# First full version: group-norm statistics, equivariant 15-term mixing and blockwise direct-plus-transposed streaming in raw Bass

A Trainium2 kernel in raw Bass, reviewed for correctness before it was run.

## The reference

~~~python
import numpy as np
import jax
import jax.numpy as jnp
def _softmax(x, axis=-1):
    return jax.nn.softmax(x, axis=axis)
def _gelu(x):
    return jax.nn.gelu(x, approximate=True)
def _silu(x):
    return jax.nn.silu(x)
def _sigmoid(x):
    return jax.nn.sigmoid(x)
def _layernorm(x, axis=-1, eps=1e-5):
    m = jnp.mean(x, axis=axis, keepdims=True)
    v = jnp.var(x, axis=axis, keepdims=True)
    return (x - m) / jnp.sqrt(v + eps)
def _scatter_add(tgt, idx, src, axis=0):
    return tgt.at[idx].add(src)
def _segment_sum(src, seg, n):
    return jax.ops.segment_sum(src, seg, n)
kernel_name = 'mk_conv_preact_d1_conv_nchw16_83440a'
def setup_inputs(seed: int = 0):
    np.random.seed(seed)
    _w = jnp.asarray
    def _rec_inputs():
        import jax
        import jax.numpy as jnp
        _gk = jax.random.key(seed)
        x = -7.109e-05 + 0.9999 * jax.random.normal(jax.random.fold_in(_gk, 1), (1, 16, 2048, 2048), jnp.float32)
        return x
    x = _rec_inputs()
    def _L0_conv_setup():
        import jax, jax.numpy as jnp
        import numpy as np
        N = 2048
        IN_DIM = 16
        OUT_DIM = 16
        def _set_partitions(items):
            if not items:
                yield []
                return
            first, rest = (items[0], items[1:])
            for part in _set_partitions(rest):
                for i in range(len(part)):
                    yield (part[:i] + [part[i] + [first]] + part[i + 1:])
                yield ([[first]] + part)
        def _partitions():
            items = [('i', 0), ('i', 1), ('o', 0), ('o', 1)]
            parts = []
            for p in _set_partitions(items):
                blocks = []
                for blk in p:
                    iset = sorted((d for t, d in blk if t == 'i'))
                    oset = sorted((d for t, d in blk if t == 'o'))
                    blocks.append((iset, oset))
                parts.append(blocks)
            return parts
        PARTITIONS = _partitions()
        def _basis_apply(X, W, blocks, eye_n, ones_n):
            blk_letters = 'ijkl'
            in_sub = [''] * 2
            for bi, (iset, oset) in enumerate(blocks):
                for d in iset:
                    in_sub[d] = blk_letters[bi]
            subs = ['bc' + ''.join(in_sub)]
            ops = [X]
            fresh = iter('uvwxyz')
            out_letter = [''] * 2
            denom = 1.0
            for bi, (iset, oset) in enumerate(blocks):
                if not oset:
                    denom *= float(N)
                    continue
                if iset:
                    base = blk_letters[bi]
                else:
                    base = next(fresh)
                    subs.append(base)
                    ops.append(ones_n)
                out_letter[oset[0]] = base
                for od in oset[1:]:
                    l2 = next(fresh)
                    subs.append(base + l2)
                    ops.append(eye_n)
                    out_letter[od] = l2
            subs.append('co')
            ops.append(W)
            expr = ','.join(subs) + '->bo' + ''.join(out_letter)
            return jnp.einsum(expr, *ops) / denom
        key = jax.random.key(seed)
        k1, k2 = jax.random.split(key)
        stdv = 0.1 / np.sqrt(IN_DIM)
        X = jax.random.normal(k1, (1, IN_DIM, N, N), dtype=jnp.float32)
        weights = jax.random.uniform(k2, (len(PARTITIONS), IN_DIM, OUT_DIM), minval=-stdv, maxval=stdv, dtype=jnp.float32)
        bias = jnp.ones((len(PARTITIONS),), dtype=jnp.float32)
        return {'X': X, 'weights': weights, 'bias': bias}
    _L0_conv_all = _L0_conv_setup()
    _L0_conv_in = {k: v for k, v in _L0_conv_all.items() if k in ('weights', 'bias', )}
    del _L0_conv_all
    return {
        "x": x,
        "L0_conv_weights": _L0_conv_in["weights"],
        "L0_conv_bias": _L0_conv_in["bias"],
    }
def reference(x, L0_conv_weights, L0_conv_bias):
    import jax
    import jax.numpy as jnp
    def _L0_conv_ref(X, weights, bias):
        import jax, jax.numpy as jnp
        import numpy as np
        N = 2048
        IN_DIM = 16
        OUT_DIM = 16
        def _set_partitions(items):
            if not items:
                yield []
                return
            first, rest = (items[0], items[1:])
            for part in _set_partitions(rest):
                for i in range(len(part)):
                    yield (part[:i] + [part[i] + [first]] + part[i + 1:])
                yield ([[first]] + part)
        def _partitions():
            items = [('i', 0), ('i', 1), ('o', 0), ('o', 1)]
            parts = []
            for p in _set_partitions(items):
                blocks = []
                for blk in p:
                    iset = sorted((d for t, d in blk if t == 'i'))
                    oset = sorted((d for t, d in blk if t == 'o'))
                    blocks.append((iset, oset))
                parts.append(blocks)
            return parts
        PARTITIONS = _partitions()
        def _basis_apply(X, W, blocks, eye_n, ones_n):
            blk_letters = 'ijkl'
            in_sub = [''] * 2
            for bi, (iset, oset) in enumerate(blocks):
                for d in iset:
                    in_sub[d] = blk_letters[bi]
            subs = ['bc' + ''.join(in_sub)]
            ops = [X]
            fresh = iter('uvwxyz')
            out_letter = [''] * 2
            denom = 1.0
            for bi, (iset, oset) in enumerate(blocks):
                if not oset:
                    denom *= float(N)
                    continue
                if iset:
                    base = blk_letters[bi]
                else:
                    base = next(fresh)
                    subs.append(base)
                    ops.append(ones_n)
                out_letter[oset[0]] = base
                for od in oset[1:]:
                    l2 = next(fresh)
                    subs.append(base + l2)
                    ops.append(eye_n)
                    out_letter[od] = l2
            subs.append('co')
            ops.append(W)
            expr = ','.join(subs) + '->bo' + ''.join(out_letter)
            return jnp.einsum(expr, *ops) / denom
        eye_n = jnp.eye(N, dtype=X.dtype)
        ones_n = jnp.ones((N,), dtype=X.dtype)
        Y = None
        for i, blocks in enumerate(PARTITIONS):
            Yi = _basis_apply(X, weights[i], blocks, eye_n, ones_n)
            Y = Yi if Y is None else Y + Yi
        return Y + jnp.sum(bias)
    def _gn(v, G=8, eps=1e-5):
        B_, C_, H_, W_ = v.shape
        g = v.reshape(B_, G, C_ // G, H_, W_)
        m = jnp.mean(g, axis=(2, 3, 4), keepdims=True)
        s = jnp.var(g, axis=(2, 3, 4), keepdims=True)
        return ((g - m) / jnp.sqrt(s + eps)).reshape(v.shape)
    def _ln_c(v, eps=1e-6):
        m = jnp.mean(v, axis=1, keepdims=True)
        s = jnp.var(v, axis=1, keepdims=True)
        return (v - m) / jnp.sqrt(s + eps)
    def _ln_t(v, eps=1e-5):
        m = jnp.mean(v, axis=-1, keepdims=True)
        s = jnp.var(v, axis=-1, keepdims=True)
        return (v - m) / jnp.sqrt(s + eps)
    def _to_tokens(v):
        B_, C_, H_, W_ = v.shape
        return v.reshape(B_, C_, H_ * W_).transpose(0, 2, 1)
    def _from_tokens(t, like):
        B_, C_, H_, W_ = like.shape
        return t.transpose(0, 2, 1).reshape(B_, C_, H_, W_)
    x = x + _L0_conv_ref(_gn(x), L0_conv_weights, L0_conv_bias)
    return x
_drawn_inputs = setup_inputs
def setup_inputs(seed=0):
    import zlib
    import numpy as np
    out = dict(_drawn_inputs(seed))
    spreads = {'L0_conv_bias': (1.0, 0.2)}
    factors = {'L0_conv_weights': 6.774}
    for name, (base, spread) in spreads.items():
        noise = np.random.default_rng([zlib.crc32(name.encode()), seed]).standard_normal(out[name].shape)
        drawn = base * np.exp(spread * noise) if base else spread * noise
        out[name] = jnp.asarray(drawn.astype(out[name].dtype))
    for name, factor in factors.items():
        out[name] = (out[name] * factor).astype(out[name].dtype)
    return out
~~~

## The kernel

A first version; none has passed the check yet.

The kernel makes one pass over x on three engines to get group-norm statistics, row means and column means. It folds the normalisation and the fifteen basis weights into one mixing matrix, per-row and per-column tables, and a diagonal table. A second pass pairs each 256×256 block with its mirror block, transposes the mirror on the Vector engine, and mixes both with one 128×128 matmul per bank. It adds the tables during accumulation and evacuation, then stores both blocks. Hand-written semaphores keep loads, turns, matmuls, evacuation and stores overlapped.

~~~python
from contextlib import ExitStack
import numpy as np
import concourse.bass as bass
from concourse import mybir
from concourse.alu_op_type import AluOpType as ALU
F32 = mybir.dt.float32
BF16 = mybir.dt.bfloat16
ACT = mybir.ActivationFunctionType
AX_X = mybir.AxisListType.X
P = 128
C = 16
N = 2048
GROUPS = 8
EPS = 1e-5
BANK = 512
ROWS1 = P // C
TILES1 = N // ROWS1
RING1 = 8
PE_COLS = 3 * BANK
POOL_COLS = N - PE_COLS
Q = 4
H = C * Q
B = 256
NB = N // B
M_BLOCK = B // Q
M_UNIT = 8
UNIT = M_UNIT * B
UNITS = M_BLOCK // M_UNIT
PIECE = 2 * UNIT
PIECES = UNITS // 2
SB = B // 32
C8 = C // 2
BLOCKS = NB + NB * (NB - 1) // 2
DIAG_BLOCKS = NB
FREE = 2
SMALL_DMAS = 14 + 16 + 1
LEAD = 3
PIECE_DMAS = Q * 16
STRIP_DMAS = SB * 2 * 16
V_DIAG, V_ROW, V_COL, VP = 0, 32, 64, 96
W_DIRECT, W_TURNED = 8, 6
FEEDS = {
    "A": (5, 12, 7),
    "B": (9, 13, 10),
    "D": (0, 3, 1),
    "K": (11, 14, W_DIRECT),
    "K2": (None, None, W_TURNED),
    "DK": (2, 4, None),
}
SLOTS = list(FEEDS)
CONSTS = {"group": P, "ones": VP, "to_vectors": VP, "to_halves": P, "eye": P, "spread": P, "mask": Q, "mask8": ROWS1}
CONST_COLS = sum(CONSTS.values())
def constants():
    p = np.arange(P)
    c1 = p // ROWS1
    out = {k: np.zeros((P, n), np.float32) for k, n in CONSTS.items()}
    per = P // GROUPS
    out["group"][:] = (p[:, None] // per == p[None, :] // per) / per
    for c in range(C):
        mine = c1 == c
        out["ones"][mine, V_ROW + c] = 1.0
        out["ones"][mine, V_COL + c] = 1.0
        for base in (V_DIAG, V_ROW, V_COL):
            out["to_vectors"][c * ROWS1, base + c] = 1.0
        for half in range(2):
            out["to_halves"][c * ROWS1, half * H + c * Q:half * H + (c + 1) * Q] = 1.0
    out["eye"][p, p] = 1.0
    for part in range(3):
        for which in range(2):
            for o in range(C):
                row = 32 * part + C * which + o
                out["spread"][row, which * H + o * Q:which * H + (o + 1) * Q] = 1.0
    out["mask"][p, p % Q] = 1.0
    out["mask8"][p, p % ROWS1] = 1.0
    return np.concatenate([out[k] for k in CONSTS], 1)
def program(nc, x, weights, bias, consts, out):
    with ExitStack() as ctx:
        def sb(name, shape, dt=F32):
            return ctx.enter_context(nc.sbuf_tensor(name, shape, dt))
        def sem(name):
            return ctx.enter_context(nc.semaphore(name))
        turned_in = sb("turned_in", [P, SB * C8 * B])
        turned_out = sb("turned_out", [P, SB * C8 * B])
        mixed_in = sb("mixed_in", [P, 2, PIECE])
        result = sb("result", [P, 2 * PIECE + B])
        psum = ctx.enter_context(nc.psum_tensor("psum", [P, 8, BANK], F32))
        mix = sb("mix", [P, P])
        spread = sb("spread", [P, P], BF16)
        along = sb("along", [VP, N], BF16)
        per_row = sb("per_row", [P, N // Q])
        on_diag = sb("on_diag", [H, N // Q])
        along_now = sb("along_now", [VP, 2, B], BF16)
        per_row_now = sb("per_row_now", [P, 2, M_BLOCK])
        mask = sb("mask", [P, Q])
        small = sb("small", [P, 64])
        diag_add = sb("diag_add", [H, M_UNIT, Q])
        tiles = turned_out[:, :].rearrange("p (k n) -> p k n", k=RING1)
        vec = result[0:VP, 0:N]
        full = result[0:VP, N:2 * N]
        pool_sum = result[:, N:N + POOL_COLS]
        row_stats = result[:, N + 512:N + 1024].rearrange("p (t k) -> p t k", k=2)
        chunk_stats = result[:, N + 1024:N + 1024 + RING1 * 24].rearrange("p (k j f) -> p k j f", k=RING1, f=6)
        ring_stats = result[:, N + 1280:N + 1280 + 2 * RING1].rearrange("p (k f) -> p k f", f=2)
        work = result[:, 2 * N:3 * N]
        parts = work.bitcast(BF16)
        at = 3 * N
        const = {}
        for k, n in CONSTS.items():
            const[k] = result[:, at:at + n]
            at += n
        all_consts = result[:, 3 * N:at]
        def table(rows, n):
            nonlocal at
            at += n
            assert at <= 2 * PIECE + B
            return result[0:rows, at - n:at]
        row_mix = table(VP, Q * P).rearrange("p (q n) -> p q n", q=Q)
        diag_mix = table(VP, Q * H).rearrange("p (q n) -> p q n", q=Q)
        along_mix = table(VP, VP)
        const_mix = table(VP, P)
        const_diag_mix = table(VP, H)
        w_vec = table(VP, len(SLOTS) * C).rearrange("p (k o) -> p k o", o=C)
        w_lower = table(P, C)
        w_upper = table(P, C)
        ones_row = table(P, P)
        bias_col = table(P, 1)
        def col(n, rows=P, width=1, base=0):
            return small[base:base + rows, n:n + width]
        tile_loaded = [sem(f"tile_loaded{k}") for k in range(RING1)]
        rows_read, cols_read, pool_read = sem("rows_read"), sem("cols_read"), sem("pool_read")
        rows_merged, rows_kept = sem("rows_merged"), sem("rows_kept")
        consts_loaded, weights_loaded, diag_loaded = sem("consts_loaded"), sem("weights_loaded"), sem("diag_loaded")
        zeroed = sem("zeroed")
        dve_step = sem("dve_step")
        masked_means, vectors_summed, vectors_raw = sem("masked_means"), sem("vectors_summed"), sem("vectors_raw")
        mean_ready, mean_summed, spread_ready, var_summed = sem("mean_ready"), sem("mean_summed"), sem("spread_ready"), sem("var_summed")
        var_ready, std_ready, scale_ready, scale_moved = sem("var_ready"), sem("std_ready"), sem("scale_ready"), sem("scale_moved")
        vectors_ready, tables_summed, setup_done = sem("vectors_ready"), sem("tables_summed"), sem("setup_done")
        pool_started = sem("pool_started")
        turned_loaded = [sem(f"turned_loaded{k}") for k in range(2)]
        direct_loaded = [sem(f"direct_loaded{k}") for k in range(2)]
        turned_ready, mixed, evacuated, taken = sem("turned_ready"), sem("mixed"), sem("evacuated"), sem("taken")
        bias_ready, diag_masked = sem("bias_ready"), sem("diag_masked")
        direct_stored = [sem(f"direct_stored{k}") for k in range(2)]
        turned_stored = [sem(f"turned_stored{k}") for k in range(2)]
        x_m = x.rearrange("c (m q) s -> c m q s", q=Q)
        out_m = out.rearrange("c (m q) s -> c m q s", q=Q)
        def block_of(p):
            return p & (NB - 1), (p + (p >> 3)) & (NB - 1)
        def half_of(par):
            return H if par == 0 else 0
        def direct_dram(t, p, kk, rr):
            r, s = block_of(p)
            return t[:, bass.ds(r * M_BLOCK + kk * 2 * M_UNIT, 2 * M_UNIT), rr, bass.ds(s * B, B)]
        def turned_dram(t, p, b, h):
            r, s = block_of(p)
            return t[h * C8:(h + 1) * C8, bass.ds(s * B + b * 32, 32), bass.ds(r * B, B)].rearrange("c s r -> s c r")
        def piece_side(t, slot, rr):
            return t[rr:H:Q, slot * PIECE:(slot + 1) * PIECE].rearrange("p (m s) -> p m s", s=B)
        def strip_side(t, par, b, h):
            lo = half_of(par) + 32 * h
            return t[lo:lo + 32, b * C8 * B:(b + 1) * C8 * B].rearrange("p (c r) -> p c r", c=C8)
        def unit_strips(t, par, k):
            lo = half_of(par)
            v = t[lo:lo + H, :].rearrange("p (b c r) -> p b c r", b=SB, c=C8)
            return v[:, :, :, k * M_UNIT * Q:(k + 1) * M_UNIT * Q].rearrange("p b c (m q) -> p m b c q", q=Q)
        mixed_flat = mixed_in[:, :, :].rearrange("p k n -> p (k n)")
        def unit_cols(k):
            return ((k // 2) % 2) * PIECE + (k % 2) * UNIT
        block = ctx.enter_context(nc.Block())
        @block.sync
        def _(sp):
            def load_tile(t, k):
                sp.dma_start(tiles[:, k, :], x[:, bass.ds(t * ROWS1, ROWS1), :]).then_inc(tile_loaded[k], 16)
            for k in range(RING1):
                load_tile(k, k)
            with sp.Fori(0, TILES1 // RING1 - 1) as i:
                for k in range(RING1):
                    sp.wait_ge(rows_read, i * RING1 + (k + 1))
                    sp.wait_ge(cols_read, i * RING1 + (k + 1))
                    sp.wait_ge(pool_read, i * RING1 + (k + 1))
                    load_tile(i * RING1 + (RING1 + k), k)
            def load_piece(p, kk):
                slot = kk % 2
                for rr in range(Q):
                    sp.dma_start(piece_side(mixed_flat, slot, rr), direct_dram(x_m, p, kk, rr)).then_inc(direct_loaded[slot], 16)
            def load_strips(p, par, bs):
                for b in bs:
                    for h in range(2):
                        sp.dma_start(strip_side(turned_in, par, b, h), turned_dram(x, p, b, h)).then_inc(turned_loaded[par], 16)
            load_strips(0, 0, range(SB))
            load_piece(0, 0)
            load_piece(0, 1)
            def block_loads(p, par, last=False):
                if not last:
                    sp.wait_ge(turned_ready, p * UNITS)
                for kk in range(PIECES):
                    if not last:
                        load_strips(p + 1, 1 - par, range(2 * kk, 2 * kk + 2))
                    if last and kk >= 2:
                        continue
                    sp.wait_ge(mixed, p * UNITS + (2 * kk + 2))
                    if kk < 2:
                        load_piece(p, kk + 2)
                    else:
                        load_piece(p + 1, kk - 2)
            with sp.Fori(0, BLOCKS // 2 - 1) as i:
                block_loads(i * 2, 0)
                block_loads(i * 2 + 1, 1)
            block_loads(BLOCKS - 2, 0)
            block_loads(BLOCKS - 1, 1, last=True)
        @block.gpsimd
        def _(pool):
            nc.gpsimd.memset(pool_sum, 0.0).then_inc(pool_started, 1)
            pool.wait_ge(pool_started, 1)
            with pool.Fori(0, TILES1 // RING1) as i:
                for k in range(RING1):
                    pool.wait_ge(tile_loaded[k], i * 16 + 16)
                    pool.wait_ge(pool_read, i * RING1 + k)
                    nc.gpsimd.tensor_tensor(pool_sum, pool_sum, tiles[:, k, PE_COLS:N], ALU.add).then_inc(pool_read, 1)
            def store_piece(p, kk):
                slot = kk % 2
                pool.wait_ge(taken, p * UNITS + (2 * kk + 2 + FREE))
                for rr in range(Q):
                    pool.dma_start(direct_dram(out_m, p, kk, rr), piece_side(result, slot, rr)).then_inc(direct_stored[slot], 16)
            def store_strips(p, par, bs):
                for b in bs:
                    for h in range(2):
                        pool.dma_start(turned_dram(out, p, b, h), strip_side(turned_out, par, b, h)).then_inc(turned_stored[par], 16)
            def block_stores(p, before=None):
                for kk in range(PIECES):
                    store_piece(p, kk)
                    if before is not None:
                        store_strips(p - 1, before, range(2 * kk, 2 * kk + 2))
            with pool.Fori(0, DIAG_BLOCKS // 2) as i:
                block_stores(i * 2)
                block_stores(i * 2 + 1)
            block_stores(DIAG_BLOCKS)
            with pool.Fori(DIAG_BLOCKS // 2, BLOCKS // 2 - 1) as i:
                block_stores(i * 2 + 1, 0)
                block_stores(i * 2 + 2, 1)
            block_stores(BLOCKS - 1, 0)
            store_strips(BLOCKS - 1, 1, range(SB))
            for slot in range(2):
                pool.wait_ge(direct_stored[slot], BLOCKS * PIECES // 2 * PIECE_DMAS)
                pool.wait_ge(turned_stored[slot], (BLOCKS - DIAG_BLOCKS) // 2 * STRIP_DMAS)
        @block.scalar
        def _(act):
            act.dma_start(all_consts, consts).then_inc(consts_loaded, 16)
            act.wait_ge(zeroed, 3)
            for slot, name in enumerate(SLOTS):
                for base, which in zip((V_DIAG, V_ROW, V_COL), FEEDS[name]):
                    if which is not None:
                        act.dma_start(w_vec[base:base + C, slot, :], weights[which]).then_inc(weights_loaded, 16)
            for half, (lower, upper) in enumerate(((W_DIRECT, W_TURNED), (W_TURNED, W_DIRECT))):
                for dst, which in ((w_lower, lower), (w_upper, upper)):
                    for rr in range(Q):
                        act.dma_start(dst[half * H + rr:(half + 1) * H:Q, :], weights[which]).then_inc(weights_loaded, 16)
            act.dma_start(bias_col[0:15, :], bias.rearrange("(p a) -> p a", a=1)).then_inc(weights_loaded, 16)
            flat = x.rearrange("c r s -> c (r s)")
            act.dma_start(vec[V_DIAG:V_DIAG + C, :], flat[:, 0:(N - 1) * (N + 1) + 1:N + 1],
                          allow_slow_non_contiguous=True).then_inc(diag_loaded, 16)
            act.wait_ge(vectors_summed, 1)
            nc.scalar.copy(vec[V_ROW:V_ROW + C, :].rearrange("p (t k) -> p k t", k=ROWS1),
                           psum[V_ROW:V_ROW + C, 4:8, :].rearrange("p b (k t) -> p (b k) t", t=TILES1)).then_inc(vectors_raw, 1)
            nc.scalar.mul(vec[V_COL:V_COL + C, :].rearrange("p (b n) -> p b n", n=BANK),
                          psum[V_COL:V_COL + C, 0:4, :], 1.0 / N).then_inc(vectors_raw, 1)
            act.wait_ge(var_ready, 1)
            nc.scalar.activation(col(9), col(8), ACT.Sqrt).then_inc(std_ready, 1)
            def bias_slices(p, par):
                r, s = block_of(p)
                nc.scalar.copy(per_row_now[:, par, :], per_row[:, bass.ds(r * M_BLOCK, M_BLOCK)]).then_inc(bias_ready, 1)
                nc.scalar.copy(along_now[:, par, :], along[:, bass.ds(s * B, B)]).then_inc(bias_ready, 1)
            act.wait_ge(setup_done, 1)
            bias_slices(0, 0)
            def evacuate_block(p, par, last=False):
                act.wait_ge(bias_ready, p * 2 + 2)
                for k in range(UNITS):
                    act.wait_ge(mixed, p * UNITS + (k + 1))
                    if k == 0 and not last:
                        bias_slices(p + 1, 1 - par)
                    if k % 2 == 0:
                        act.wait_ge(direct_stored[(k // 2) % 2], p * (2 * PIECE_DMAS) + (k // 4) * PIECE_DMAS)
                        act.wait_ge(taken, p * UNITS + k)
                    banks = psum[:, 4 * (k % 2):4 * (k % 2) + 4, :].rearrange("p b (m s) -> p (b m) s", s=B)
                    for m in range(M_UNIT):
                        lo = unit_cols(k) + m * B
                        one = nc.scalar.activation(result[:, lo:lo + B], banks[:, m, :], ACT.Identity,
                                                   bias=per_row_now[:, par, k * M_UNIT + m:k * M_UNIT + m + 1])
                    one.then_inc(evacuated, 1)
            with act.Fori(0, BLOCKS // 2 - 1) as i:
                evacuate_block(i * 2, 0)
                evacuate_block(i * 2 + 1, 1)
            evacuate_block(BLOCKS - 2, 0)
            evacuate_block(BLOCKS - 1, 1, last=True)
        @block.tensor
        def _(pe):
            pe.wait_ge(consts_loaded, 16)
            def column_sums(t, k, first=False):
                pe.wait_ge(tile_loaded[k], t * 16 + 16)
                for j in range(PE_COLS // BANK):
                    one = nc.tensor.matmul(psum[0:VP, j, :], const["ones"], tiles[:, k, j * BANK:(j + 1) * BANK],
                                           start=first, stop=False, skip_group_check=True)
                one.then_inc(cols_read, 1)
            for k in range(RING1):
                column_sums(0, k, first=(k == 0))
            with pe.Fori(1, TILES1 // RING1) as i:
                for k in range(RING1):
                    column_sums(i, k)
            pe.wait_ge(pool_read, TILES1)
            nc.tensor.matmul(psum[0:VP, 3, :], const["ones"], pool_sum, start=True, stop=True)
            pe.wait_ge(masked_means, 1)
            for j in range(4):
                one = nc.tensor.matmul(psum[0:VP, 4 + j, :], const["ones"], work[:, j * BANK:(j + 1) * BANK],
                                       start=True, stop=True)
            one.then_inc(vectors_summed, 1)
            pe.wait_ge(vectors_raw, 2)
            pe.wait_ge(mean_ready, 1)
            nc.tensor.matmul(psum[:, 0, 0:1], const["group"], col(0), start=True, stop=True).then_inc(mean_summed, 1)
            pe.wait_ge(spread_ready, 1)
            nc.tensor.matmul(psum[:, 1, 0:1], const["group"], col(6), start=True, stop=True).then_inc(var_summed, 1)
            pe.wait_ge(scale_ready, 1)
            nc.tensor.matmul(psum[:, 2, 0:2], const["to_halves"], col(14, width=2), start=True, stop=True)
            nc.tensor.matmul(psum[0:VP, 3, 0:2], const["to_vectors"], col(14, width=2), start=True, stop=True).then_inc(scale_moved, 1)
            pe.wait_ge(vectors_ready, 1)
            vec_m = vec.rearrange("p (m q) -> p q m", q=Q)
            for j in range(4):
                nc.tensor.matmul(psum[0:VP, j, :], along_mix, vec[:, j * BANK:(j + 1) * BANK], start=True, stop=True)
            for rr in range(Q):
                nc.tensor.matmul(psum[:, 4, :], row_mix[:, rr, :], vec_m[:, rr, :], start=(rr == 0), stop=(rr == Q - 1))
            for rr in range(Q):
                nc.tensor.matmul(psum[0:H, 5, :], diag_mix[:, rr, :], vec_m[:, rr, :], start=(rr == 0), stop=(rr == Q - 1))
            nc.tensor.matmul(psum[:, 6, 0:1], const_mix, col(20, VP), start=True, stop=False)
            nc.tensor.matmul(psum[:, 6, 0:1], ones_row, bias_col, start=False, stop=True)
            nc.tensor.matmul(psum[0:H, 7, 0:1], const_diag_mix, col(20, VP), start=True, stop=True).then_inc(tables_summed, 1)
            pe.wait_ge(setup_done, 1)
            def mix_block(p, par):
                for k in range(UNITS):
                    if k == 0:
                        pe.wait_ge(bias_ready, p * 2 + 2)
                    if k % 2 == 0:
                        pe.wait_ge(direct_loaded[(k // 2) % 2], p * (2 * PIECE_DMAS) + (k // 4 + 1) * PIECE_DMAS)
                    pe.wait_ge(turned_ready, p * UNITS + (k + 1))
                    pe.wait_ge(evacuated, p * UNITS + (k + 1))
                    for j in range(4):
                        lo = unit_cols(k) + j * BANK
                        nc.tensor.matmul(psum[:, 4 * (k % 2) + j, :], mix[:, :], mixed_flat[:, lo:lo + BANK],
                                         start=True, stop=False, skip_group_check=True)
                    for j in range(4):
                        one = nc.tensor.matmul(psum[:, 4 * (k % 2) + j, :].rearrange("p (m s) -> p m s", s=B),
                                               spread[0:VP, :],
                                               along_now[:, par, :].unsqueeze(1).to_broadcast([VP, BANK // B, B]),
                                               start=False, stop=True, skip_group_check=True)
                    one.then_inc(mixed, 1)
            with pe.Fori(0, BLOCKS // 2) as i:
                mix_block(i * 2, 0)
                mix_block(i * 2 + 1, 1)
        @block.vector
        def _(dve):
            v = nc.vector
            steps = [0]
            def link(ins):
                steps[0] += 1
                ins.then_inc(dve_step, 1)
                dve.wait_ge(dve_step, steps[0])
            v.memset(vec, 0.0).then_inc(zeroed, 1)
            v.memset(w_vec, 0.0).then_inc(zeroed, 1)
            v.memset(bias_col, 0.0).then_inc(zeroed, 1)
            v.memset(ones_row, 1.0)
            v.memset(diag_mix, 0.0)
            link(v.memset(row_mix, 0.0))
            dve.wait_ge(consts_loaded, 16)
            dve.wait_ge(weights_loaded, SMALL_DMAS * 16)
            slot_of = {name: w_vec[:, n, :] for n, name in enumerate(SLOTS)}
            for rr in range(Q):
                v.tensor_copy(row_mix[:, rr, rr:H:Q], slot_of["A"])
                v.tensor_copy(row_mix[:, rr, H + rr:P:Q], slot_of["B"])
                v.tensor_copy(diag_mix[:, rr, rr:H:Q], slot_of["D"])
            for part in range(3):
                v.tensor_copy(along_mix[:, 32 * part:32 * part + C], slot_of["B"])
                v.tensor_copy(along_mix[:, 32 * part + C:32 * part + 2 * C], slot_of["A"])
            link(v.tensor_tensor(slot_of["K"], slot_of["K"], slot_of["K2"], ALU.add))
            for half in range(2):
                v.tensor_copy(const_mix[:, half * H:(half + 1) * H].rearrange("p (o q) -> p o q", q=Q),
                              slot_of["K"].unsqueeze(2).to_broadcast([VP, C, Q]))
            v.tensor_copy(const_diag_mix.rearrange("p (o q) -> p o q", q=Q),
                          slot_of["DK"].unsqueeze(2).to_broadcast([VP, C, Q]))
            v.tensor_copy(spread[:, :], const["spread"])
            link(v.tensor_copy(mask[:, :], const["mask"]))
            with dve.Fori(0, TILES1 // RING1) as i:
                for k in range(RING1):
                    dve.wait_ge(tile_loaded[k], i * 16 + 16)
                    for j in range(4):
                        one = v.bn_stats(chunk_stats[:, k, j, :], tiles[:, k, j * BANK:(j + 1) * BANK])
                    one.then_inc(rows_read, 1)
                for k in range(RING1):
                    dve.wait_ge(rows_read, i * RING1 + (k + 1))
                    one = v.bn_aggr(ring_stats[:, k, :], chunk_stats[:, k, :, :])
                one.then_inc(rows_merged, 1)
                dve.wait_ge(rows_merged, i + 1)
                v.tensor_copy(row_stats[:, bass.ds(i * RING1, RING1), :], ring_stats[:, :, :]).then_inc(rows_kept, 1)
            dve.wait_ge(rows_kept, TILES1 // RING1)
            v.tensor_tensor(work.rearrange("p (k t) -> p k t", k=ROWS1),
                            row_stats[:, :, 0].unsqueeze(1).to_broadcast([P, ROWS1, TILES1]),
                            const["mask8"].unsqueeze(2).to_broadcast([P, ROWS1, TILES1]), ALU.mult).then_inc(masked_means, 1)
            link(v.bn_stats(col(24, width=6), row_stats[:, :, 0]))
            link(v.bn_aggr(col(0, width=2), col(24, width=6)))
            link(v.tensor_reduce(col(2), row_stats[:, :, 1], AX_X, ALU.add))
            link(v.scalar_tensor_tensor(col(3), col(2), 1.0 / TILES1, col(1), ALU.mult, ALU.add))
            v.tensor_copy(col(31), col(0)).then_inc(mean_ready, 1)
            dve.wait_ge(mean_summed, 1)
            link(v.tensor_copy(col(4), psum[:, 0, 0:1]))
            link(v.tensor_tensor(col(5), col(0), col(4), ALU.subtract))
            link(v.tensor_tensor(col(7), col(5), col(5), ALU.mult))
            v.tensor_tensor(col(6), col(7), col(3), ALU.add).then_inc(spread_ready, 1)
            dve.wait_ge(var_summed, 1)
            v.tensor_scalar_add(col(8), psum[:, 1, 0:1], EPS).then_inc(var_ready, 1)
            dve.wait_ge(std_ready, 1)
            link(v.reciprocal(col(10), col(9)))
            link(v.tensor_tensor(col(11), col(10), col(10), ALU.mult))
            link(v.tensor_tensor(col(12), col(11), col(8), ALU.mult))
            link(v.tensor_scalar(col(13), col(12), -0.5, 1.5, ALU.mult, ALU.add))
            link(v.tensor_tensor(col(14), col(10), col(13), ALU.mult))
            v.scalar_tensor_tensor(col(15), col(4), -1.0, col(14), ALU.mult, ALU.mult).then_inc(scale_ready, 1)
            dve.wait_ge(scale_moved, 1)
            v.tensor_copy(col(16, width=2), psum[:, 2, 0:2])
            link(v.tensor_copy(col(18, VP, 2), psum[0:VP, 3, 0:2]))
            dve.wait_ge(diag_loaded, 16)
            link(v.tensor_scalar(vec, vec, col(18, VP), col(19, VP), ALU.mult, ALU.add))
            link(v.tensor_reduce(col(21, VP), vec, AX_X, ALU.add))
            link(v.tensor_scalar_mul(col(20, VP), col(21, VP), 1.0 / N))
            v.tensor_copy(col(20, C, base=V_COL), col(19, C, base=V_COL)).then_inc(vectors_ready, 1)
            for half, w in enumerate((w_lower, w_upper)):
                link(v.tensor_scalar_mul(w, w, col(16)))
                link(v.tensor_tensor(mix[:, half * H:(half + 1) * H].rearrange("p (o q) -> p o q", q=Q),
                                     w.unsqueeze(2).to_broadcast([P, C, Q]),
                                     mask[:, :].unsqueeze(1).to_broadcast([P, C, Q]), ALU.mult))
            link(v.tensor_tensor(mix[:, :], mix[:, :], const["eye"], ALU.add))
            dve.wait_ge(tables_summed, 1)
            v.tensor_copy(col(22), psum[:, 6, 0:1])
            link(v.tensor_copy(col(23, H), psum[0:H, 7, 0:1]))
            v.tensor_scalar_add(per_row[:, :], psum[:, 4, :], col(22))
            v.tensor_scalar_add(on_diag[:, :], psum[0:H, 5, :], col(23, H))
            link(v.tensor_copy(full.rearrange("p (b n) -> p b n", n=BANK), psum[0:VP, 0:4, :]))
            high, middle = parts[0:VP, 0:N], parts[0:VP, N:2 * N]
            link(v.tensor_copy(high, full))
            link(v.tensor_tensor(full, full, high, ALU.subtract))
            link(v.tensor_copy(middle, full))
            link(v.tensor_tensor(full, full, middle, ALU.subtract))
            v.tensor_copy(along[0:32, :], high[0:32, :])
            v.tensor_copy(along[32:64, :], middle[32:64, :])
            link(v.tensor_copy(along[64:96, :], full[64:96, :]))
            v.memset(col(60), 0.0).then_inc(evacuated, FREE)
            v.memset(col(61), 0.0).then_inc(taken, FREE)
            v.memset(col(62), 0.0).then_inc(setup_done, 1)
            def turn(p, par, k, piece_freed=True):
                if k == 0:
                    dve.wait_ge(turned_loaded[par], p * (STRIP_DMAS // 2) + (STRIP_DMAS // 2 * (2 - par)))
                if k % 2 == 0 and piece_freed:
                    dve.wait_ge(mixed, p * UNITS + k - 2)
                lo = unit_cols(k)
                v.transpose(mixed_flat[H:P, lo:lo + UNIT], unit_strips(turned_in, par, k)).then_inc(turned_ready, 1)
            def add_diagonal(p, k):
                r, _ = block_of(p)
                dve.wait_ge(evacuated, p * UNITS + (k + 1 + FREE))
                v.tensor_tensor(diag_add[:, :, :],
                                on_diag[:, bass.ds(r * M_BLOCK + k * M_UNIT, M_UNIT)].unsqueeze(2).to_broadcast([H, M_UNIT, Q]),
                                mask[0:H, :].unsqueeze(1).to_broadcast([H, M_UNIT, Q]), ALU.mult).then_inc(diag_masked, 1)
                dve.wait_ge(diag_masked, p * UNITS + (k + 1))
                lo = unit_cols(k) + k * M_UNIT * Q
                step = B + Q
                here = result[0:H, lo:lo + M_UNIT * step].rearrange("p (m s) -> p m s", s=step)[:, :, 0:Q]
                v.tensor_tensor(here, here, diag_add[:, :, :], ALU.add).then_inc(taken, 1)
            def turn_back(p, par, k):
                dve.wait_ge(evacuated, p * UNITS + (k + 1 + FREE))
                if k == 0:
                    dve.wait_ge(turned_stored[par], p * (STRIP_DMAS // 2) - (DIAG_BLOCKS + par) * (STRIP_DMAS // 2))
                lo = unit_cols(k)
                v.transpose(unit_strips(turned_out, par, k), result[H:P, lo:lo + UNIT]).then_inc(taken, 1)
            def ahead(p, par, k, last):
                if k + LEAD < UNITS:
                    turn(p, par, k + LEAD)
                elif not last:
                    turn(p + 1, 1 - par, k + LEAD - UNITS)
            def finish_block(p, par, diagonal=False, last=False):
                for k in range(UNITS):
                    if diagonal:
                        add_diagonal(p, k)
                    else:
                        turn_back(p, par, k)
                    ahead(p, par, k, last)
            for k in range(LEAD):
                turn(0, 0, k, piece_freed=False)
            with dve.Fori(0, DIAG_BLOCKS // 2) as i:
                finish_block(i * 2, 0, diagonal=True)
                finish_block(i * 2 + 1, 1, diagonal=True)
            with dve.Fori(DIAG_BLOCKS // 2, BLOCKS // 2 - 1) as i:
                finish_block(i * 2, 0)
                finish_block(i * 2 + 1, 1)
            finish_block(BLOCKS - 2, 0)
            finish_block(BLOCKS - 1, 1, last=True)
def kernel(x, L0_conv_weights, L0_conv_bias):
    import concourse.bacc as bacc
    from concourse.bass_utils import run_bass_kernel_spmd
    nc = bacc.Bacc("TRN2", target_bir_lowering=False, num_devices=1)
    arrays = {
        "in_x": np.ascontiguousarray(x),
        "in_weights": np.ascontiguousarray(L0_conv_weights),
        "in_bias": np.ascontiguousarray(L0_conv_bias),
        "in_consts": constants(),
    }
    aps = {n: nc.dram_tensor(n, a.shape, mybir.dt.from_np(a.dtype), kind="ExternalInput").ap() for n, a in arrays.items()}
    out = nc.dram_tensor("out_0", (1, C, N, N), F32, kind="ExternalOutput").ap()
    program(nc, aps["in_x"].rearrange("a c r s -> (a c) r s"), aps["in_weights"], aps["in_bias"], aps["in_consts"],
            out.rearrange("a c r s -> (a c) r s"))
    r = run_bass_kernel_spmd(nc, [arrays], core_ids=[0])
    return r.results[0]["out_0"]
~~~

## The check

The check is the build for the chip, then a run in the instruction-level simulator with its race detector on. The run must end, and the outputs must be finite and agree with the reference within bounds. The ways it can end:

A. it passes
B. a data race: two accesses to the same memory (SBUF, PSUM or DRAM) that nothing orders, a PSUM bank conflict among them
C. a semaphore race: a wait that different increments can meet, or an increment or clear that is not ordered with a wait and can change what the wait sees
D. deadlock or hang: instructions wait on each other for ever, whether the build finds the cycle, the simulator stops, or the run times out
E. NaN or inf turns up in an output or on the way
F. wrong values: finite, but they differ from the reference by more than the check allows
G. a read of memory that was never written or still holds another tile's data, or an access out of bounds
H. the build refuses the kernel: no space, an operand or instruction that the hardware rules do not allow, or a check of the builder such as low-precision accumulation
I. the chip stops the program with an error

## The review, before the run

**Least trusted: the small-weight loads.** The Scalar queue issues many DMAs on one semaphore, `weights_loaded`, and the Vector engine waits once: `dve.wait_ge(weights_loaded, SMALL_DMAS * 16)`, with `SMALL_DMAS = 14 + 16 + 1`, so 496.

Counting the issues:
- `FEEDS` has A 3, B 3, D 3 (index 0 is not None), K 3, K2 1 and DK 2. That is 15 DMAs, one per basis weight 0..14.
- The `w_lower`/`w_upper` loops give 2 × 2 × 4 = 16.
- `bias_col` gives 1.

The total is 32 DMAs, or 512 increments, against a wait for 496. No other line waits on this semaphore. Any 31 completions can meet the wait, or a mixture of partial ones. The Trainium skill's DMA page says a DMA counts its engines separately and that nothing orders DMAs across the 16 engines.

After the wait, DVE reads `w_vec`, and later scales `w_lower` and `w_upper`. PE reads `bias_col` through `ones_row`, ordered through `vectors_ready`, which comes after the same wait. One load can therefore be unordered with its reader. Values may come out right in a run, but a race detector should object at the wait (ambiguous increments), or else at the data.

**Phase 1, found safe.**
- Ring reuse: SP waits `rows_read`, `cols_read` and `pool_read` at `i * RING1 + (k + 1)` before reloading slot k. Each `tile_loaded[k]` has one DMA in flight.
- `chunk_stats` and `ring_stats` are guarded by `rows_merged` and the next trip's `rows_read`.
- `pool_sum` is chained on `pool_read`, and PE waits for 256.
- PSUM banks 0–3 are rewritten only after `vectors_raw` reaches 2.

**Setup, found safe.**
- The set-partition order gives 8 = direct, 6 = transposed, A = (5, 12, 7), B = (9, 13, 10), D = (0, 3, 1), constants 11/14 and diagonal constants 2/4. These agree with the tables.
- The shift enters through `K` + `K2` at `V_COL`.
- Unused `vec` rows are zeroed, and the three-way bf16 split keeps fp32 accuracy.
- The tables aliased into `result` end at column 8173 of 8448. ACT overwrites them only after `setup_done`.

**Main loop, found safe.** With U = 8p + k:
- PE waits `evacuated` ≥ U+1. With FREE = 2 this means unit U−2 has left its banks.
- ACT waits `taken` ≥ U on even k, so units U−4 and U−3 are taken. It also waits `direct_stored` for the previous piece in that slot.
- `direct_loaded`: 128p + 64(k//4 + 1) matches four DMAs per piece.
- `turned_loaded`: 128p + 256 or 128p + 128 matches both parities.
- `turned_stored`: 128(p − 8 − par) is right, with final totals 4608 (`direct_stored`) and 3584 (`turned_stored`).
- `turn(p+1, …, 0)` comes at k = 5, when `mixed` has reached 8p+6, so SP can issue the last strips. No cycle appears.
- `along_now` is rewritten only after the previous block is fully mixed. `per_row_now` and `diag_add` rely on same-engine in-order write-after-read.

**Shapes and space.** SBUF totals about 203.6 KiB of roughly 208. The diagonal view ends at 6368 + 2080 = 8448, exactly the tensor width. `block_of` covers 8 diagonal blocks and all 28 pairs once. The five-dimensional transpose operand merges (b, c) into one step, leaving three free dimensions. `load_tile` pairs a [128, 2048] side with a [16, 8, 2048] side, and the narrow transpose shapes depend on the builder, so some build risk remains.

**Numerics.** One Newton step refines the reciprocal square root, and the matmul on x is fp32. Nothing here suggests NaN or a tolerance failure.

Chances: A 4%, B 20%, C 60%, D 2%, E 1%, F 3%, G 2%, H 7%, I 1%.

Forecast: C

## The result

The version failed with a semaphore race.

~~~text
SemaphoreRace: DVE (I-2448) waits for semaphore $114 weights_loaded >= 496, which can be met by Activation (I-1614) (incremented it to 16), Activation (I-1615) (incremented it to 32), Activation (I-1616) (incremented it to 48), Activation (I-1617) (incremented it to 64), Activation (I-1618) (incremented it to 80), Activation (I-1619) (incremented it to 96), Activation (I-1620) (incremented it to 112), Activation (I-1621) (incremented it to 128), Activation (I-1622) (incremented it to 144), Activation (I-1623) (incremented it to 160), Activation (I-1624) (incremented it to 176), Activation (I-1625) (incremented it to 192), Activation (I-1626) (incremented it to 208), Activation (I-1627) (incremented it to 224), Activation (I-1628) (incremented it to 240), Activation (I-1629) (incremented it to 256), Activation (I-1630) (incremented it to 272), Activation (I-1631) (incremented it to 288), Activation (I-1632) (incremented it to 304), Activation (I-1633) (incremented it to 320), Activation (I-1634) (incremented it to 336), Activation (I-1635) (incremented it to 352), Activation (I-1636) (incremented it to 368), Activation (I-1637) (incremented it to 384), Activation (I-1638) (incremented it to 400), Activation (I-1639) (incremented it to 416), Activation (I-1640) (incremented it to 4 [cut]
~~~

## The repair

A later version passed the same check. Against the failing version:

~~~diff
--- before.py
+++ after.py
@@ -33,7 +33,6 @@
 BLOCKS = NB + NB * (NB - 1) // 2
 DIAG_BLOCKS = NB
 FREE = 2
-SMALL_DMAS = 14 + 16 + 1
 LEAD = 3
 PIECE_DMAS = Q * 16
 STRIP_DMAS = SB * 2 * 16
@@ -48,6 +47,7 @@
     "DK": (2, 4, None),
 }
 SLOTS = list(FEEDS)
+SMALL_DMAS = sum(w is not None for f in FEEDS.values() for w in f) + 4 * Q + 1
 CONSTS = {"group": P, "ones": VP, "to_vectors": VP, "to_halves": P, "eye": P, "spread": P, "mask": Q, "mask8": ROWS1}
 CONST_COLS = sum(CONSTS.values())
 def constants():
@@ -147,13 +147,15 @@
         out_m = out.rearrange("c (m q) s -> c m q s", q=Q)
         def block_of(p):
             return p & (NB - 1), (p + (p >> 3)) & (NB - 1)
+        def place(eng, p):
+            return tuple(z if isinstance(z, int) else eng.snap(eng.to_reg(z)) for z in block_of(p))
         def half_of(par):
             return H if par == 0 else 0
-        def direct_dram(t, p, kk, rr):
-            r, s = block_of(p)
+        def direct_dram(t, at_block, kk, rr):
+            r, s = at_block
             return t[:, bass.ds(r * M_BLOCK + kk * 2 * M_UNIT, 2 * M_UNIT), rr, bass.ds(s * B, B)]
-        def turned_dram(t, p, b, h):
-            r, s = block_of(p)
+        def turned_dram(t, at_block, b, h):
+            r, s = at_block
             return t[h * C8:(h + 1) * C8, bass.ds(s * B + b * 32, 32), bass.ds(r * B, B)].rearrange("c s r -> s c r")
         def piece_side(t, slot, rr):
             return t[rr:H:Q, slot * PIECE:(slot + 1) * PIECE].rearrange("p (m s) -> p m s", s=B)
@@ -180,30 +182,32 @@
                     sp.wait_ge(cols_read, i * RING1 + (k + 1))
                     sp.wait_ge(pool_read, i * RING1 + (k + 1))
                     load_tile(i * RING1 + (RING1 + k), k)
-            def load_piece(p, kk):
+            def load_piece(at_block, kk):
                 slot = kk % 2
                 for rr in range(Q):
-                    sp.dma_start(piece_side(mixed_flat, slot, rr), direct_dram(x_m, p, kk, rr)).then_inc(direct_loaded[slot], 16)
-            def load_strips(p, par, bs):
+                    sp.dma_start(piece_side(mixed_flat, slot, rr), direct_dram(x_m, at_block, kk, rr)).then_inc(direct_loaded[slot], 16)
+            def load_strips(at_block, par, bs):
                 for b in bs:
                     for h in range(2):
-                        sp.dma_start(strip_side(turned_in, par, b, h), turned_dram(x, p, b, h)).then_inc(turned_loaded[par], 16)
-            load_strips(0, 0, range(SB))
-            load_piece(0, 0)
-            load_piece(0, 1)
+                        sp.dma_start(strip_side(turned_in, par, b, h), turned_dram(x, at_block, b, h)).then_inc(turned_loaded[par], 16)
+            first = block_of(0)
+            load_strips(first, 0, range(SB))
+            load_piece(first, 0)
+            load_piece(first, 1)
             def block_loads(p, par, last=False):
+                here, following = place(sp, p), None if last else place(sp, p + 1)
                 if not last:
                     sp.wait_ge(turned_ready, p * UNITS)
                 for kk in range(PIECES):
                     if not last:
-                        load_strips(p + 1, 1 - par, range(2 * kk, 2 * kk + 2))
+                        load_strips(following, 1 - par, range(2 * kk, 2 * kk + 2))
                     if last and kk >= 2:
                         continue
                     sp.wait_ge(mixed, p * UNITS + (2 * kk + 2))
                     if kk < 2:
-                        load_piece(p, kk + 2)
+                        load_piece(here, kk + 2)
                     else:
-                        load_piece(p + 1, kk - 2)
+                        load_piece(following, kk - 2)
             with sp.Fori(0, BLOCKS // 2 - 1) as i:
                 block_loads(i * 2, 0)
                 block_loads(i * 2 + 1, 1)
@@ -218,20 +222,22 @@
                     pool.wait_ge(tile_loaded[k], i * 16 + 16)
                     pool.wait_ge(pool_read, i * RING1 + k)
                     nc.gpsimd.tensor_tensor(pool_sum, pool_sum, tiles[:, k, PE_COLS:N], ALU.add).then_inc(pool_read, 1)
-            def store_piece(p, kk):
+            def store_piece(p, at_block, kk):
                 slot = kk % 2
                 pool.wait_ge(taken, p * UNITS + (2 * kk + 2 + FREE))
                 for rr in range(Q):
-                    pool.dma_start(direct_dram(out_m, p, kk, rr), piece_side(result, slot, rr)).then_inc(direct_stored[slot], 16)
-            def store_strips(p, par, bs):
+                    pool.dma_start(direct_dram(out_m, at_block, kk, rr), piece_side(result, slot, rr)).then_inc(direct_stored[slot], 16)
+            def store_strips(at_block, par, bs):
                 for b in bs:
                     for h in range(2):
-                        pool.dma_start(turned_dram(out, p, b, h), strip_side(turned_out, par, b, h)).then_inc(turned_stored[par], 16)
+                        pool.dma_start(turned_dram(out, at_block, b, h), strip_side(turned_out, par, b, h)).then_inc(turned_stored[par], 16)
             def block_stores(p, before=None):
+                here = place(pool, p)
+                behind = None if before is None else place(pool, p - 1)
                 for kk in range(PIECES):
-                    store_piece(p, kk)
+                    store_piece(p, here, kk)
                     if before is not None:
-                        store_strips(p - 1, before, range(2 * kk, 2 * kk + 2))
+                        store_strips(behind, before, range(2 * kk, 2 * kk + 2))
             with pool.Fori(0, DIAG_BLOCKS // 2) as i:
                 block_stores(i * 2)
                 block_stores(i * 2 + 1)
@@ -240,7 +246,7 @@
                 block_stores(i * 2 + 1, 0)
                 block_stores(i * 2 + 2, 1)
             block_stores(BLOCKS - 1, 0)
-            store_strips(BLOCKS - 1, 1, range(SB))
+            store_strips(block_of(BLOCKS - 1), 1, range(SB))
             for slot in range(2):
                 pool.wait_ge(direct_stored[slot], BLOCKS * PIECES // 2 * PIECE_DMAS)
                 pool.wait_ge(turned_stored[slot], (BLOCKS - DIAG_BLOCKS) // 2 * STRIP_DMAS)
@@ -277,7 +283,8 @@
                 act.wait_ge(bias_ready, p * 2 + 2)
                 for k in range(UNITS):
                     act.wait_ge(mixed, p * UNITS + (k + 1))
-                    if k == 0 and not last:
+                    if k == 1 and not last:
+                        act.wait_ge(evacuated, p * UNITS + FREE)
                         bias_slices(p + 1, 1 - par)
                     if k % 2 == 0:
                         act.wait_ge(direct_stored[(k // 2) % 2], p * (2 * PIECE_DMAS) + (k // 4) * PIECE_DMAS)
@@ -393,8 +400,9 @@
                     for j in range(4):
                         one = v.bn_stats(chunk_stats[:, k, j, :], tiles[:, k, j * BANK:(j + 1) * BANK])
                     one.then_inc(rows_read, 1)
+                dve.wait_ge(rows_read, i * RING1 + RING1)
+                v.memset(col(63), 0.0)
                 for k in range(RING1):
-                    dve.wait_ge(rows_read, i * RING1 + (k + 1))
                     one = v.bn_aggr(ring_stats[:, k, :], chunk_stats[:, k, :, :])
                 one.then_inc(rows_merged, 1)
                 dve.wait_ge(rows_merged, i + 1)
@@ -463,6 +471,7 @@
             def add_diagonal(p, k):
                 r, _ = block_of(p)
                 dve.wait_ge(evacuated, p * UNITS + (k + 1 + FREE))
+                dve.wait_ge(taken, p * UNITS + (k + FREE))
                 v.tensor_tensor(diag_add[:, :, :],
                                 on_diag[:, bass.ds(r * M_BLOCK + k * M_UNIT, M_UNIT)].unsqueeze(2).to_broadcast([H, M_UNIT, Q]),
                                 mask[0:H, :].unsqueeze(1).to_broadcast([H, M_UNIT, Q]), ALU.mult).then_inc(diag_masked, 1)
~~~

## Which parts matter

Each of these was run through the same check:

- only the part of the repair at lines 36 to 51 (from `SMALL_DMAS = 14 + 16 + 1`) of the failing version: failed with a data race ("RaceCondition: Single-core race (core 0) / WRITE(diag_add) without proper synchronization with prior op READ(diag_add) which is DVE instruction #1390, but this WRITE is only synchronized with DVE instructions through #1389. / Prior Instruction I-2677 : DVE TensorTensor wait:S[diag_masked]>=R[DVE_tmp_2674] out=[dt.float32@result_set:[[8448, 64], [260, 8], [1, 4]]] in=[dt.float32@result_set:[[8448, 64], [260, 8], [1, 4]], dt.float32@diag_add_set:[[32, 64], [1, 32]]] op=AluOpType.add  update:S[taken]++1")
- only the part of the repair at lines 396 to 466 (from `for k in range(RING1):`) of the failing version: failed with a semaphore race, as before
- the repair without its part at lines 36 to 51 (from `SMALL_DMAS = 14 + 16 + 1`) of the failing version: failed with a semaphore race, as before
- the repair without its part at lines 396 to 466 (from `for k in range(RING1):`) of the failing version: failed with a data race ("RaceCondition: Single-core race (core 0) / WRITE(diag_add) without proper synchronization with prior op READ(diag_add) which is DVE instruction #1390, but this WRITE is only synchronized with DVE instructions through #1389. / Prior Instruction I-2726 : DVE TensorTensor wait:S[diag_masked]>=R[DVE_tmp_2723] out=[dt.float32@result_set:[[8448, 64], [260, 8], [1, 4]]] in=[dt.float32@result_set:[[8448, 64], [260, 8], [1, 4]], dt.float32@diag_add_set:[[32, 64], [1, 32]]] op=AluOpType.add  update:S[taken]++1")

## Why

**Cause.** The constant `SMALL_DMAS = 14 + 16 + 1` gives 31, but the Scalar queue issues 32 DMAs on `weights_loaded`.

- `FEEDS` holds 15 indices that are not None: A, B, D and K have three each, K2 has one and DK has two. Each of the basis weights 0 to 14 appears once.
- The `w_lower` and `w_upper` loops issue 2 × 2 × 4 = 16.
- The `bias_col` load is one more.

Each DMA adds 16, so the semaphore ends at 512. The only wait on it is `dve.wait_ge(weights_loaded, SMALL_DMAS * 16)`, which asks for 496. That is one whole DMA short.

**The message.** Any 31 of the 32 completions bring the semaphore to 496, so no particular increment stands behind the wait. The tool therefore lists the Activation DMAs as increments that can meet it, starting with I-1614 at 16. The printed list is cut off in the entry for I-1640, the 27th, so its end is not shown.

After the wait, DVE copies `w_vec` into the mixing tables. Later it scales `w_lower` and `w_upper`, and PE reads `bias_col`. The `w_vec` copies rest on this one wait.

**What removes it.** The part at lines 36 to 51 replaces the constant with `sum(w is not None for f in FEEDS.values() for w in f) + 4 * Q + 1`, which is 15 + 16 + 1 = 32. The wait becomes 512, the full total, so it can pass only when every DMA has completed. This cures the ordering and does not merely quiet the checker.

The runs agree. With that part alone the semaphore race is gone. With the rest of the repair but not that part, the same race returns.

**A second fault behind it.** With the count corrected, the check stops on a data race over `diag_add`. In `add_diagonal`, the second `tensor_tensor` reads `diag_add` and increments `taken`. The next call overwrites `diag_add` after waiting only for `evacuated`. DVE has waited for its own earlier mask product through `diag_masked`, but not for the add that read it. That matches "only synchronized with DVE instructions through #1389" against a reader at #1390.

The repair adds `dve.wait_ge(taken, p * UNITS + (k + FREE))`. `taken` starts at FREE = 2 and gains one per unit, so this value is reached exactly when the previous unit's add is done. Leaving out the part at lines 396 to 466 brings the same race back. That part alone still fails with the semaphore race.

**Not settled.**
- The part at lines 396 to 466 also holds the single `rows_read` wait and `v.memset(col(63), 0.0)`. These were not run apart from the `taken` wait. The `diag_add` message points to the `taken` wait.
- Moving `bias_slices` to k = 1 behind `act.wait_ge(evacuated, p * UNITS + FREE)` was not run alone. In the failing version, rewriting `per_row_now` has the same shape as the `diag_add` race: at k = 0 of block p, `mixed` vouches for evacuation only through unit 6 of the block before.
- The `place` and `snap` changes were not run alone. They do not touch `weights_loaded` or `diag_add`.
- The two run parts together, without the rest, were not run.

## On a chip

It could do harm: the DMA page of the Trainium skill says completions of DMAs sharing a semaphore can fill the count before one transfer has fully landed, so DVE could read a weight still zeroed or only partly loaded and give wrong values with no error. No run shown measured this, and loads used only after the first pass over x have a long time to land.

## The review in hindsight

The forecast was right, and the deciding step was counting the issues from the code: "The total is 32 DMAs, or 512 increments, against a wait for 496." It also named the checker's objection, "ambiguous increments".

The runs show one flaw. Under "Main loop, found safe" the review says "`per_row_now` and `diag_add` rely on same-engine in-order write-after-read". That assumed the detector accepts program order on one engine as ordering. The run with only the count corrected stopped on exactly that write to `diag_add`.

The code held a warning. The kernel already puts `dve.wait_ge(diag_masked, p * UNITS + (k + 1))` between two DVE instructions, and `link` does the same throughout the setup. `add_diagonal`, however, has no wait on `taken`, the only semaphore its reading add increments. The `per_row_now` half of the sentence is neither confirmed nor refuted by a run.

## What to carry to other kernels

When many DMAs share one semaphore and one wait covers them all, count the issued DMAs from the loops and tables that create them, and compare with the waited value. Where those DMAs are in flight together and nothing orders them, a wait below their total names no particular transfer; deriving the count from the same table that issues the loads, as the repair does for the `FEEDS` loads, keeps that part equal, while a part still written by hand, such as `4 * Q + 1`, must be recounted when its loops change. In hand-synchronised code, also give a reused scratch buffer a wait on its last reader before the next write, even when both run on one engine: the checker rejected `diag_add` without it.
